# A change to a kernel

A Trainium2 kernel in raw Bass. Each change is traced through the code before it is run; then its result is given, and at the end why.

## The inputs

The reference program's inputs, by name, type and shape:

~~~text
x: float32 [3125, 256]
src: int32 [50000]
dst: int32 [50000]
edge_weight: float32 [50000]
L0_gnn_eps: float32 []
L0_gnn_W1: float32 [256, 512]
L0_gnn_b1: float32 [512]
L0_gnn_g1: float32 [512]
L0_gnn_beta1: float32 [512]
L0_gnn_W2: float32 [512, 1024]
L0_gnn_b2: float32 [1024]
L0_gnn_g2: float32 [1024]
L0_gnn_beta2: float32 [1024]
L0_gnn_W3: float32 [1024, 512]
L0_gnn_b3: float32 [512]
L0_gnn_g3: float32 [512]
L0_gnn_beta3: float32 [512]
L0_gnn_W4: float32 [512, 256]
L0_gnn_b4: float32 [256]
L0_ffn_router_w1: float32 [256, 128]
L0_ffn_router_b1: float32 [128]
L0_ffn_router_w2: float32 [128, 6]
L0_ffn_router_b2: float32 [6]
L0_ffn_expert_w1: float32 [6, 256, 256]
L0_ffn_expert_b1: float32 [6, 256]
L0_ffn_expert_w2: float32 [6, 256, 256]
L0_ffn_expert_b2: float32 [6, 256]
L0_ffn_expert_w3: float32 [6, 256, 256]
L0_ffn_expert_b3: float32 [6, 256]
L1_gnn_kernel: float32 [256, 256]
L1_gnn_bias: float32 [256]
L1_ffn_attention_mask: float32 [8, 1, 1, 128]
L1_ffn_wr: float32 [256, 1]
L1_ffn_br: float32 [1]
L1_ffn_w1: float32 [256, 1024]
L1_ffn_b1: float32 [1024]
L1_ffn_w2: float32 [1024, 256]
L1_ffn_b2: float32 [256]
L2_gnn_W1l: float32 [512, 256]
L2_gnn_b1: float32 [512]
L2_gnn_W1r: float32 [512, 256]
L2_gnn_W2l: float32 [256, 512]
L2_gnn_b2: float32 [256]
L2_gnn_W2r: float32 [256, 512]
L2_ffn_W_gat: float32 [256, 16]
L2_ffn_att_src: float32 [4, 4]
L2_ffn_att_dst: float32 [4, 4]
L2_ffn_b_gat: float32 [16]
L2_ffn_ln_gamma: float32 [16]
L2_ffn_ln_beta: float32 [16]
L2_ffn_W1: float32 [4, 256, 512]
L2_ffn_b1: float32 [4, 512]
L2_ffn_W2: float32 [4, 512, 256]
L2_ffn_b2: float32 [4, 256]
L2_ffn_edge_index: int32 [2, 32768]
L3_gnn_W: float32 [256, 256]
L3_gnn_b: float32 [256]
L3_ffn_gate_w: float32 [256, 16]
L3_ffn_gate_b: float32 [16]
L3_ffn_w1: float32 [16, 256, 512]
L3_ffn_b1: float32 [16, 512]
L3_ffn_w2: float32 [16, 512, 256]
L3_ffn_b2: float32 [16, 256]
L3_ffn_gamma: float32 [256]
L3_ffn_beta: float32 [256]
~~~

## The kernel

This version passes the check below. Parts that the changes do not touch are left out, as marked.

~~~python
from contextlib import ExitStack
import numpy as np
import concourse.bass as bass
import concourse.mybir as mybir
F32 = mybir.dt.float32
I32 = mybir.dt.int32
U32 = mybir.dt.uint32
ALU = mybir.AluOpType
ACT = mybir.ActivationFunctionType
AX = mybir.AxisListType
N = 3125
P = 125
NT = N // P
D = 256
DK = D // 128
LANES = 128
# ... lines 17 to 34 left out
Y_AT = 0
ACC_AT = Y_AT + NT * D
LATER_AT = ACC_AT + NT * D
WEIGHTS_AT = LATER_AT + 2304
YT_AT = WEIGHTS_AT + 4096
X_AT = YT_AT + DK * N
TMP_AT = X_AT + NT * D
# ... lines 42 to 44 left out
REC_AT = ARENA - 2 * REC_MAIN - REC_GAT
EARLY_AT = REC_AT - (LANES + T_MAIN)
class Steps:
    def __init__(self, eng, sem):
        self.eng, self.sem, self.n, self.turn = eng, sem, 0, 0
# ... lines 50 to 52 left out
    def then(self, ins):
        self.done(ins)
        self.eng.wait_ge(self.sem, self.turn + self.n)
# ... lines 56 to 58 left out
    def lag(self, ins, behind):
        self.done(ins)
        self.eng.wait_ge(self.sem, self.turn + self.n - behind)
    def all(self):
        self.eng.wait_ge(self.sem, self.turn + self.n)
    def enter(self, i, each):
        self.first, self.each, self.turn = self.n, each, i * each
    def leave(self, turns):
        assert self.n == self.first + self.each, (self.n - self.first, self.each)
        self.n, self.turn = self.first + self.each * turns, 0
# ... lines 69 to 92 left out
    def sem(self, name):
        self.sems.append(self.nc.alloc_semaphore(f"{self.name}_{name}"))
        return self.sems[-1]
    def psum(self, name, shape, dtype=F32):
# ... lines 97 to 102 left out
    def take(self, *shape, rows=LANES, dtype=None):
        words = int(np.prod(shape))
        assert self.at + words <= self.end, (self.at, words, self.end)
        v = self.t[0:rows, self.at:self.at + words]
        self.at += words
        if dtype is not None:
            v = v.bitcast(dtype)
        if len(shape) == 2:
            v = v.rearrange("p (a b) -> p a b", a=shape[0])
        elif len(shape) == 3:
            v = v.rearrange("p (a b c) -> p a b c", a=shape[0], b=shape[1])
        return v
# ... lines 115 to 126 left out
        "after": sb("after", [LANES, LANES]),
# ... lines 128 to 161 left out
class Scatter:
    def __init__(self, c, a, parts, n_each, table):
        self.dma, self.table, self.parts, self.n_each = c["pool_dma"], table, parts, n_each
# ... lines 165 to 172 left out
    def run(self, ph, pool, turns=None):
        turns = self.turns - self.at if turns is None else turns
        copied = ph.sem("ring_copied")
        counts = ph.sem("ring_turns")
        def turn(i, at, first=False):
            for h in range(2):
                if not first:
                    self.dma.wait(pool, h, at * GROUP)
                of = (at * 2 + h) * GROUP
                pool.tensor_copy(self.rec_ring[:, h, :, :], self.rec[:, bass.ds(of, GROUP), :])
                pool.tensor_copy(self.slot_ring[:, h, :], self.slot[:, bass.ds(of, GROUP)]).then_inc(copied, 1)
                pool.wait_ge(copied, i * 2 + (h + 1))
                pool.sem_inc(counts, 1)
                for j in range(GROUP):
                    pool.indirect_dma_start(
                        self.table,
                        bass.IndirectOffsetOnAxis(ap=self.slot_ring[:, h, j:j + 1].bitcast(U32), axis=0),
                        self.rec_ring[:, h, j, :], None).then_inc(self.dma.sems[h], 16)
        first = 0
        if self.at == 0:
            turn(0, 0, first=True)
            first = 1
# ... lines 195 to 207 left out
def bucket_sort(nc, name, c, arena, key, other, weight, parts, tiles, place_scale, scatter, places, spill=None, beside=None,
                clear=None):
    n_each = key.shape[0] // parts
    table, rec, slot_i = scatter.table, scatter.rec, scatter.slot
# ... lines 212 to 226 left out
    first = a.take(NT)
    cmp = shared[0:1, 0:NT * tiles].rearrange("p (t b) -> p t b", b=NT)
    place_f = a.take(tiles, rows=1)
    with Phase(nc, name) as ph:
# ... lines 231 to 238 left out
        ps = ph.psum("sums", [LANES, 2, 512])
# ... lines 240 to 258 left out
        def _(dve):
# ... lines 260 to 264 left out
            dve.wait_ge(loaded, 32 if weight is None else 48)
# ... lines 266 to 312 left out
        def _(act):
            act.wait_ge(slots_ready, 1)
            for to, of in zip(spill, (flat(rec), slot_i)):
                act.dma_start(to, of).then_inc(spilled, 16)
            act.wait_ge(spilled, 32)
def degrees(nc, name, c, a, scatter, degree, beside):
# ... lines 319 to 324 left out
    with Phase(nc, name) as ph:
        step, ready, used = (ph.sem(x) for x in ("dve_step", "group_ready", "group_used"))
        ps = ph.psum("deg", [LANES, 512])
# ... lines 328 to 348 left out
        def _(pe):
            pe.sem_inc(used, 2)
            def turn(i, first=False, final=False):
                for h in range(2):
                    pe.wait_ge(ready, i * 2 + (h + 1))
                    for j in range(GROUP):
                        last = pe.matmul(ps[0:P, 0:NT], by_target[:, h, j, :], by_bucket[:, h, j, 0:NT],
                                         start=(first and h == 0 and j == 0), stop=(final and h == 1 and j == GROUP - 1))
                    last.then_inc(used, 1)
# ... lines 358 to 360 left out
            turn(scatter.turns - 1, final=True)
def records(view, table):
    return view, table.rearrange("(t p) c -> p t c", p=LANES)
def load(nc, name, loads):
    with Phase(nc, name) as ph:
# ... lines 366 to 368 left out
        def _(sp):
            for to, of in loads:
                sp.dma_start(to, of).then_inc(s, 16)
            sp.wait_ge(s, 16 * len(loads))
def graph_sum(nc, name, c, arena, rows, rec, places, acc, tiles, weighted, bias=None, arrived=(), table=None):
# ... lines 374 to 378 left out
    with Phase(nc, name) as ph:
# ... lines 380 to 386 left out
        ps = ph.psum("sum", [LANES, 2, 4, D])
# ... lines 388 to 391 left out
        def _(sp):
            if bias is not None:
                sp.dma_start(bias[0], bias[1].unsqueeze(0).to_broadcast([P, D])).then_inc(bias_loaded, 16)
            for s, dmas in arrived:
                sp.wait_ge(s, 16 * dmas)
            if table is not None:
                to, of = records(rec, table)
                for i in range(bodies):
                    turn = slice(i * RING * GROUP, (i + 1) * RING * GROUP)
                    sp.dma_start(to[:, turn, :], of[:, turn, :]).then_inc(loaded, 16)
                    sp.wait_ge(loaded, 16 * i + 16)
        @block.scalar
        def _(act):
            with act.Fori(0, bodies) as i:
                if table is not None:
                    act.wait_ge(loaded, i * 16 + 16)
                for h in range(RING):
                    act.wait_ge(summed, i * QUADS + (2 * h + 2))
                    act.copy(own[:, h, :, :], rec[:, bass.ds((i * RING + h) * GROUP, GROUP), :])\
# ... lines 411 to 439 left out
        def _(dve):
            st = Steps(dve, step)
            dve.sem_inc(freed, 2)
            if bias is None:
                st.then(dve.memset(acc, 0.0))
            else:
                dve.wait_ge(bias_loaded, 16)
                st.then(dve.tensor_copy(acc.rearrange("p (t d) -> p t d", d=D), across(bias[0], NT)))
# ... lines 448 to 458 left out
            def add_group(i, h):
# ... lines 460 to 462 left out
                for q in range(2):
                    dve.wait_ge(summed, i * QUADS + (QUADS + 2 * h + q + 1))
                    for j in range(4):
                        to = acc[:, bass.ds(place[4 * q + j], D)]
# ... lines 467 to 473 left out
                    add_group(i, h)
                    one_hot(i + 1, h)
            st.leave(bodies - 1)
            for h in range(RING):
                add_group(bodies - 1, h)
OUT_BANKS = 4
def quads():
    return [(t, min(4, NT - t)) for t in range(0, NT, 4)]
# ... lines 482 to 488 stand in the diff
        quad_ready = ph.sem("quad_ready")
        transposed = ph.sem("transposed")
        copied = ph.sem("copied")
# ... lines 492 to 498 stand in the diff
            combine.begin(ph, block)
        @block.sync
# ... lines 501 to 506 stand in the diff
                sp.wait_ge(s, 16 * dmas)
            if table is not None:
                rows = table.rearrange("(t p) d -> p t d", p=P)
                for q, (t, n) in enumerate(quads()):
# ... lines 511 to 536 stand in the diff
                act.activation(roots[:, t:t + n], roots[:, t:t + n], ACT.Sqrt).then_inc(rooted, 1)
            def copy(q, t, n):
                for k in range(DK):
                    u = DK * q + k
                    act.wait_ge(transposed, u + 1)
                    act.copy(yt[:, k, t * P:(t + n) * P], ps[:, u % 8, 0:n * P]).then_inc(copied, 1)
            if roots is not None and combine is None:
                act.wait_ge(asked, 1)
                root(0, NT)
            if yt is None:
                return
            for q, (t, n) in enumerate(quads()):
                if combine is not None:
                    act.wait_ge(asked, q + 1)
                    root(t, n)
                    if q:
                        copy(q - 1, *quads()[q - 1])
                else:
                    copy(q, t, n)
            if combine is not None:
                copy(q, t, n)
        if combine is not None:
            combine.finished()
def row_statistics(dve, st, x, stats, mean, root, spare, tiles=range(NT), before=None):
    for t in tiles:
        if before is not None:
            before(t)
        st.done(dve.bn_stats(stats[:, t, :], x[:, t, :]))
    st.all()
    half = D // 2
    lo, hi = tiles[0], tiles[-1] + 1
    stats, mean, root, spare = stats[:, lo:hi, :], mean[:, lo:hi], root[:, lo:hi], spare[:, lo:hi]
    st.then(dve.tensor_tensor(mean, stats[:, :, 1], stats[:, :, 4], ALU.add))
    st.then(dve.tensor_scalar_mul(mean, mean, 0.5))
    st.then(dve.tensor_tensor(spare, stats[:, :, 1], mean, ALU.subtract))
    st.then(dve.tensor_tensor(spare, spare, spare, ALU.mult))
    st.then(dve.tensor_tensor(root, stats[:, :, 2], stats[:, :, 5], ALU.add))
# ... lines 574 to 584 stand in the diff
                st.then(dve.tensor_tensor(xt, xt, acc, ALU.add))
            else:
                st.then(dve.scalar_tensor_tensor(xt, acc, plus[1][:, t:t + 1], xt, ALU.mult, ALU.add))
        def normalize(first, n):
            for t in range(first, first + n):
                last = dve.tensor_scalar(y[:, t, :], x[:, t, :], mean[:, t:t + 1], root[:, t:t + 1],
                                         ALU.subtract, ALU.mult)
            last.then_inc(quad_ready, 1)
        if combine is None:
            row_statistics(dve, st, x, stats, mean, root, spare, before=plus and add).then_inc(asked, 1)
            dve.wait_ge(rooted, 1)
            st.then(dve.reciprocal(root, root))
            for first, n in quads():
                normalize(first, n)
            return
        def later(q, first, n):
            dve.wait_ge(rooted, q + 1)
            st.then(dve.reciprocal(root[:, first:first + n], root[:, first:first + n]))
            normalize(first, n)
        for q, (first, n) in enumerate(quads()):
            row_statistics(dve, st, x, stats, mean, root, spare, range(first, first + n),
# ... lines 606 to 614 stand in the diff
        loaded = ph.sem("weights_loaded")
        multiplied = ph.sem("multiplied")
        written = ph.sem("written")
        free = ph.sem("psum_free")
        counted = ph.sem("stats_done")
        ps = ph.psum("out", [LANES, m, 512])
        block = ph.block()
        beside_work(ph, block, beside)
        @block.sync
        def _(sp):
            for _, w, w_dram in products:
                sp.dma_start(w, w_dram.rearrange("(k p) f -> p k f", p=LANES)).then_inc(loaded, 16)
        @block.tensor
        def _(pe):
            pe.wait_ge(loaded, 16 * len(products) + 16)
            def chunk(n, at, cols):
                for fo in range(m):
                    pe.wait_ge(free, n * m + (fo + 1))
                    parts = [(rhs, w, k) for rhs, w, _ in products for k in range(w.shape[1])]
                    for i, (rhs, w, k) in enumerate(parts):
                        last = pe.matmul(ps[:, fo, 0:cols], w[:, k, fo * LANES:(fo + 1) * LANES],
                                         rhs[:, k, bass.ds(at, cols)], start=(i == 0), stop=(i == len(parts) - 1))
                    last.then_inc(multiplied, 1)
# ... lines 638 to 641 left out
        def _(act):
            with nc.allow_non_contiguous_dma(reason="a column of biases"):
                act.dma_start(bias[0], bias[1].rearrange("(m p) -> p m", p=LANES)).then_inc(loaded, 16)
            act.wait_ge(loaded, 16 * len(products) + 16)
            act.sem_inc(free, m)
            def chunk(n, at, cols):
                for fo in range(m):
                    act.wait_ge(multiplied, n * m + (fo + 1))
                    act.activation(out[:, fo, bass.ds(at, cols)], ps[:, fo, 0:cols], func,
                                   bias=bias[0][:, fo:fo + 1]).then_inc(free, 1)
# ... lines 652 to 655 left out
        def _(dve):
            if stats is None:
# ... lines 658 to 665 left out
def batch_norm_elu(nc, name, a, h, stats, gamma, beta, beside=None, later=()):
# ... lines 667 to 670 left out
    with Phase(nc, name) as ph:
        loaded = ph.sem("loaded")
        step = ph.sem("dve_step")
        asked = ph.sem("root_asked")
        rooted = ph.sem("root_ready")
# ... lines 676 to 682 left out
        def _(sp):
            with nc.allow_non_contiguous_dma(reason="a column of parameters"):
                sp.dma_start(g, gamma.rearrange("(m p) -> p m", p=LANES)).then_inc(loaded, 16)
                sp.dma_start(b, beta.rearrange("(m p) -> p m", p=LANES)).then_inc(loaded, 16)
            for s, to, of in later:
                sp.dma_start(to, of).then_inc(s, 16)
        @block.vector
        def _(dve):
# ... lines 691 to 694 left out
            dve.tensor_scalar_add(scale, mv[:, :, 1], EPS).then_inc(asked, 1)
            dve.wait_ge(rooted, 1)
# ... lines 697 to 706 left out
        def _(act):
            act.wait_ge(asked, 1)
            act.activation(scale, scale, ACT.Sqrt).then_inc(rooted, 1)
            act.wait_ge(scaled, 1)
            for f in range(m):
                if f >= 2:
                    act.wait_ge(freed, f - 1)
                act.activation(e[:, f % 2, :], h[:, f, :], ACT.Exp, bias=shift[:, f:f + 1],
                               scale=scale[:, f:f + 1]).then_inc(act_step, 1)
                act.wait_ge(act_step, f + 1)
                act.activation(h[:, f, :], h[:, f, :], ACT.Relu, bias=shift[:, f:f + 1],
                               scale=scale[:, f:f + 1]).then_inc(split, 1)
def project(nc, name, ht, w, w_dram, out, bias=None, add=False, table=None, arrives={}, later=()):
    with Phase(nc, name) as ph:
        loaded = ph.sem("loaded")
        multiplied = ph.sem("multiplied")
        added = ph.sem("added")
        step = ph.sem("dve_step")
        stored = ph.sem("stored")
        ps = ph.psum("out", [LANES, 8, 512])
        block = ph.block()
        ks = w.shape[1]
        n_loads = 1 + (bias is not None)
        @block.sync
        def _(sp):
            sp.dma_start(w, w_dram.rearrange("(k p) f -> p k f", p=LANES)).then_inc(loaded, 16)
            if bias is not None:
                sp.dma_start(bias[0], bias[1].unsqueeze(0).to_broadcast([P, D])).then_inc(loaded, 16)
            for s, to, of in later:
                sp.dma_start(to, of).then_inc(s, 16)
            if table is not None:
                rows = table.rearrange("(t p) d -> p t d", p=P)
                for t, n in quads():
                    sp.wait_ge(added, t + n)
                    sp.dma_start(rows[:, t:t + n, :], out[:, t:t + n, :]).then_inc(stored, 16)
                sp.wait_ge(stored, 16 * len(quads()))
        @block.tensor
        def _(pe):
            pe.wait_ge(loaded, 16 * n_loads)
            for t in range(NT):
# ... lines 747 to 751 left out
                last.then_inc(multiplied, 1)
        @block.vector
        def _(dve):
            st = Steps(dve, step)
            dve.wait_ge(loaded, 16 * n_loads)
            for t in range(NT):
# ... lines 758 to 762 left out
                dve.wait_ge(multiplied, t + 1)
                if add:
                    dve.tensor_tensor(out[:, t, :], out[:, t, :], ps[0:P, t % 8, 0:D], ALU.add).then_inc(added, 1)
                elif bias is not None:
                    dve.tensor_tensor(out[:, t, :], bias[0], ps[0:P, t % 8, 0:D], ALU.add).then_inc(added, 1)
                else:
                    dve.tensor_copy(out[:, t, :], ps[0:P, t % 8, 0:D]).then_inc(added, 1)
def experts(nc, name, c, a, yt, target, hidden, last_w, gates, bias_gates, last_b, count, func, beside=None):
# ... lines 771 to 793 left out
    with Phase(nc, name) as ph:
        loaded = [ph.sem(f"weights_loaded{h}") for h in range(2)]
        small_loaded = ph.sem("last_bias_loaded")
        multiplied = [ph.sem(f"multiplied{s}") for s in range(stages)]
# ... lines 798 to 806 left out
        banks = [list(range(4))] if stages == 2 else [[0, 1], [2, 3]]
# ... lines 808 to 816 left out
        def _(sp):
            sp.dma_start(lb_sb, last_b).then_inc(small_loaded, 16)
            with sp.Fori(0, turns) as i:
                for h in range(2):
                    e = i * 2 + h
                    sp.wait_ge(multiplied[-1], i * per_turn + (h + 1) * len(pairs))
# ... lines 823 to 833 left out
        def _(pe):
# ... lines 835 to 850 left out
            pe.sem_inc(multiplied[-1], per_turn)
            with pe.Fori(0, turns) as i:
                for h in range(2):
                    pe.wait_ge(loaded[h], i * (16 * n_w) + 16 * n_w)
                    for s, n in order():
                        at, cols = CHUNKS[n]
                        if s < stages - 1:
                            if s > 0:
                                pe.wait_ge(written[s - 1], hid(i, h, n + 1, s - 1) + len(banks[s - 1]))
                            for m in range(units[s]):
# ... lines 861 to 868 left out
                                last.then_inc(multiplied[s], 1)
                        else:
                            pe.wait_ge(written[s - 1], hid(i, h, n + 1, s - 1) + len(banks[s - 1]))
                            ks = widths[-1] // LANES
                            for u, (t, tiles) in enumerate(pairs):
# ... lines 874 to 883 left out
                                last.then_inc(multiplied[s], 1)
        @block.scalar
        def _(act):
            for q, (t, n) in enumerate(quads()):
                act.wait_ge(g_t, q + 1)
                act.copy(gates_t[:, t * P:(t + n) * P], ps_h[0:n_bias, q % 4, 0:n * P]).then_inc(g_c, 1)
            for s in range(stages - 1):
                act.sem_inc(written[s], len(banks[s]))
            with act.Fori(0, turns) as i:
                for h in range(2):
                    act.wait_ge(loaded[h], i * (16 * n_w) + 16 * n_w)
                    for s, n in order():
# ... lines 896 to 898 left out
                        for m in range(units[s]):
                            act.wait_ge(multiplied[s], hid(i, h, n, s) + (m + 1))
                            act.activation(h_sb[s][:, n % 2, m, 0:cols],
                                           ps_h[:, banks[s][m % len(banks[s])], 0:cols], func,
                                           bias=b_sb[s][:, h, m:m + 1]).then_inc(written[s], 1)
        @block.vector
        def _(dve):
# ... lines 906 to 911 left out
            with dve.Fori(0, turns) as i:
# ... lines 913 to 916 left out
                for h in range(2):
                    dve.wait_ge(gate_ready, i * 2 + 2)
                    for u, (t, tiles) in enumerate(pairs):
                        v = h * len(pairs) + u
                        dve.wait_ge(multiplied[-1], i * per_turn + (per_turn + v + 1))
# ... lines 922 to 932 left out
def send_to_experts(nc, name, c, a, y, one, two, slots, expert_of, table):
# ... lines 934 to 938 left out
    tiles_of, upto, first = a.take(e), a.take(e), a.take(e)
# ... lines 940 to 944 left out
    before = a.take(LANES)
# ... lines 946 to 949 left out
        ps = ph.psum("sums", [LANES, 2, 512])
# ... lines 951 to 1001 left out
def run_experts(nc, name, c, a, table, expert_of, hidden, last, out_table, func):
    e, _, f = hidden[0][0].shape
# ... lines 1004 to 1018 left out
    with Phase(nc, name) as ph:
        weights = [[ph.sem(f"weights{s}_loaded{h}") for h in range(2)] for s in layers]
        last_weights = [ph.sem(f"last_weights_loaded{h}") for h in range(2)]
        rows = [ph.sem(f"rows_loaded{h}") for h in range(2)]
        turned = ph.sem("rows_turned")
        turned_copied = ph.sem("rows_copied")
        multiplied = [ph.sem(f"multiplied{s}") for s in layers]
# ... lines 1026 to 1028 left out
        stored = c["pool_dma"]
# ... lines 1030 to 1036 left out
        def _(sp):
            def load_rows(t, h):
                sp.dma_start(xs[h], rows_in[bass.ds(t, 1)].rearrange("t p s d -> p (t s) d")).then_inc(rows[h], 16)
            def load_tile(t, h, more=True):
                ex = sp.value_load(expert_of[0:1, bass.ds(t, 1)], min_val=0, max_val=e - 1)
                for s in layers:
                    sp.wait_ge(multiplied[s], t * units + units)
                    sp.wait_ge(hidden_written[s], t * units + units)
                    w, b = hidden[s]
                    sp.dma_start(w_sb[s][h], w[bass.ds(ex, 1), :, :].rearrange("e (k p) f -> p (e k) f", p=LANES))\
                      .then_inc(weights[s][h], 16)
                    with nc.allow_non_contiguous_dma(reason="a column of biases"):
                        sp.dma_start(b_sb[s][h], b[bass.ds(ex, 1), :].rearrange("e (m p) -> p (e m)", p=LANES))\
                          .then_inc(weights[s][h], 16)
# ... lines 1051 to 1066 left out
        def _(pe):
            def turn(t, h):
                pe.wait_ge(rows[h], (t - h) * 8 + 16)
                for s in range(2):
                    for k in range(DK):
                        done = pe.transpose(ps_t[:, k, s * LANES:(s + 1) * LANES], xs[h][:, s, k * LANES:(k + 1) * LANES],
                                            c["ident"])
                done.then_inc(turned, 1)
            def layer(s, t, h):
                pe.wait_ge(weights[s][h], (t - h) * 16 + 32)
                if s == 0:
                    pe.wait_ge(turned_copied, t + 1)
                    of = xt[h]
                else:
                    pe.wait_ge(hidden_written[s - 1], t * units + 3 * units)
                    of = hid[s - 1][h]
                for m in range(units):
# ... lines 1084 to 1087 left out
                    done.then_inc(multiplied[s], 1)
# ... lines 1089 to 1172 left out
        self.fetched, self.table, self.slots = c["pool_dma"], table, slots
        self.weights, self.target = (w_one, w_two), target
        self.rows = a.take(RING, 2, D, rows=P)
# ... lines 1176 to 1198 left out
def last_norm(nc, name, a, combine, x, y, gamma, beta, out):
# ... lines 1200 to 1202 left out
    with Phase(nc, name) as ph:
        loaded, step, asked, rooted, ready, stored = (
# ... lines 1205 to 1267 left out
    return (a.take(e, rows=P), a.take(NT, e, rows=P), a.take(NT, e, rows=P), a.take(NT, e, rows=P),
            a.take(NT, rows=P), a.take(NT, rows=P), a.take(NT, rows=P), a.take(NT, rows=P))
def router(nc, name, c, a, src_t, w_dram, b_dram, scores, gates=None, softmax=False, picks=None):
# ... lines 1271 to 1275 left out
    tmp = picks or (best_two_places(a, e) if gates is not None else None)
    with Phase(nc, name) as ph:
        loaded = ph.sem("loaded")
        multiplied = ph.sem("multiplied")
# ... lines 1280 to 1282 left out
        asked = ph.sem("exp_asked")
        answered = ph.sem("exp_done")
        ps = ph.psum("scores", [LANES, 512])
# ... lines 1286 to 1323 left out
def choose_half(nc, name, c, a, scores, gate, chosen, beside=None):
# ... lines 1325 to 1329 left out
    with Phase(nc, name) as ph:
        repeated = ph.sem("scores_repeated")
        turned = ph.sem("quads_turned")
        copied = ph.sem("quads_copied")
        step = ph.sem("dve_step")
        ps = ph.psum("row", [LANES, len(quads()), 512])
# ... lines 1336 to 1362 left out
                st.then(dve.scalar_tensor_tensor(spare[:, lo:hi], row[:, lo:hi], own, c["after"][0:P, 0:P],
                                                 ALU.is_equal, ALU.mult, accum_out=part[:, 2, t:t + 1]))
# ... lines 1365 to 1377 left out
def attention_scores(nc, name, c, arena, src_t, rec, places, w, picks, src_table):
# ... lines 1379 to 1401 left out
    def node_terms():
        with Phase(nc, name + "_terms") as ph:
            loaded, multiplied, step, stored = (ph.sem(x) for x in ("loaded", "multiplied", "dve_step", "stored"))
# ... lines 1405 to 1409 left out
            def _(sp):
# ... lines 1411 to 1416 left out
                sp.wait_ge(stored, 16)
            @block.tensor
            def _(pe):
# ... lines 1420 to 1424 left out
                last.then_inc(multiplied, 1)
            @block.vector
            def _(dve):
                st = Steps(dve, step)
                dve.wait_ge(loaded, 48)
                dve.wait_ge(multiplied, 1)
# ... lines 1431 to 1438 left out
    def maxima():
# ... lines 1440 to 1447 left out
        with Phase(nc, name + "_max") as ph:
# ... lines 1449 to 1472 left out
            def _(act):
# ... lines 1474 to 1479 left out
                def group(i, h, more):
                    g = i * RING + h
                    gathered.wait(act, h, i * GROUP + GROUP)
                    act.copy(edge[:, bass.ds(g * GROUP, GROUP), :], ring[:, h, :, 0:ROW]).then_inc(kept, 1)
                    act.wait_ge(missed, g + 1)
                    for q in range(2):
                        u = 2 * h + q
                        act.wait_ge(turned, i * units + (units + u + 1 - MASKS))
                        for x in range(by_act):
                            for j in range(quad):
                                last = act.activation(masked[:, u % MASKS, j, x * P:(x + 1) * P],
                                                      miss[:, h, quad * q + j, :], ACT.Identity, scale=-BIG,
                                                      bias=ring[:, h, quad * q + j, 16 + x:17 + x])
# ... lines 1493 to 1504 left out
            def _(dve):
                st = Steps(dve, step)
                def mark(i, h):
                    dve.wait_ge(act_masked, i * units + (2 * h + 2))
                    of = rec[:, bass.ds((i * RING + h) * GROUP, GROUP), 1]
                    dve.tensor_tensor(miss[:, h, :, :], over(of, P), across(c["lane"][:, 0:P], GROUP),
                                      ALU.not_equal).then_inc(missed, 1)
                def mask(i, h, q):
# ... lines 1513 to 1516 left out
                    of = slice(quad * q, quad * (q + 1))
# ... lines 1518 to 1537 left out
                def turn(i, more):
                    for u in range(units):
                        if u % 2 == 0:
                            if u + 4 < units:
                                mark(i, u // 2 + 2)
                            elif more:
                                mark(i + 1, u // 2 + 2 - RING)
                        if u + 2 < units:
                            mask(i, (u + 2) // 2, u % 2)
                        elif more:
                            mask(i + 1, 0, u % 2)
                        reduce(i, u // 2, u % 2)
# ... lines 1550 to 1573 left out
    def target_terms():
        rest = Arena(arena, a.at, YT_AT).take(NT, DST_ROW, rows=P)
        with Phase(nc, name + "_targets") as ph:
            step, asked, answered = (ph.sem(x) for x in ("dve_step", "exp_asked", "exp_done"))
            block = ph.block()
            @block.vector
            def _(dve):
# ... lines 1581 to 1598 left out
                dve.sem_inc(asked, 1)
# ... lines 1600 to 1605 left out
            def _(act):
                act.wait_ge(asked, 1)
                act.activation(self_e, self_e, ACT.Exp).then_inc(answered, 1)
    def target_rows():
# ... lines 1610 to 1614 left out
        with Phase(nc, name + "_rows") as ph:
            hot_ready = ph.sem("hot_ready")
            turned = ph.sem("groups_turned")
            copied = ph.sem("groups_copied")
            multiplied = ph.sem("groups_multiplied")
            taken = ph.sem("groups_taken")
# ... lines 1621 to 1624 left out
            def _(dve):
# ... lines 1626 to 1629 left out
                def take(i, h):
                    g = i * RING + h
                    dve.wait_ge(multiplied, g + 1)
                    dve.tensor_reduce(edge_dst[:, bass.ds(g * GROUP, GROUP), :],
                                      ps[:, h % 2, 0:GROUP * STRIDE].rearrange("p (g x w) -> p g w x", g=GROUP, x=PARTS),
                                      AX.X, ALU.add).then_inc(taken, 1)
                dve.sem_inc(taken, 2)
# ... lines 1637 to 1645 left out
            def _(act):
                with act.Fori(0, bodies) as i:
                    for h in range(RING):
                        g = i * RING + h
                        act.wait_ge(turned, g + (RING + 1))
                        act.copy(hot_t[:, h % 2, :, :], ps_t[0:P, h % 2, :, :]).then_inc(copied, 1)
            @block.tensor
            def _(pe):
                pe.sem_inc(turned, RING)
                def turn(g, h):
                    pe.wait_ge(hot_ready, g + 1)
                    for j in range(GROUP):
                        last = pe.transpose(ps_t[0:P, h % 2, j, :], hot_b[:, h, j, :], ident_b)
                    last.then_inc(turned, 1)
                def multiply(g, h):
                    _, place = nc.values_load_multi_w_load_instructions(
                        places[0:1, bass.ds(g * GROUP, GROUP)], engines=(mybir.EngineType.PE,),
                        min_val=0, max_val=(NT - 1) * STRIDE)
                    pe.wait_ge(copied, g + 1)
                    pe.wait_ge(taken, g + 1)
                    for j in range(GROUP):
                        last = pe.matmul(ps[:, h % 2, j * STRIDE:(j + 1) * STRIDE], hot_t[:, h % 2, j, :],
                                         flat(target_parts)[:, bass.ds(place[j], STRIDE)], start=True, stop=True)
                    last.then_inc(multiplied, 1)
# ... lines 1670 to 1679 left out
    def edge_weights():
        with Phase(nc, name + "_edges") as ph:
            step, asked, answered = (ph.sem(x) for x in ("dve_step", "exp_asked", "exp_done"))
            block = ph.block()
            @block.vector
            def _(dve):
# ... lines 1686 to 1691 left out
                dve.sem_inc(asked, 1)
# ... lines 1693 to 1698 left out
            def _(act):
                act.wait_ge(asked, 1)
                act.activation(weight, weight, ACT.Exp).then_inc(answered, 1)
    def edge_sums():
        with Phase(nc, name + "_sum") as ph:
# ... lines 1704 to 1710 left out
            def _(dve):
                st = Steps(dve, step)
                st.ahead(ACCS)
                def one_hot(i, h):
                    dve.wait_ge(summed, i * RING + (h + 1))
                    of = rec[:, bass.ds((i * RING + h) * GROUP, GROUP), :]
# ... lines 1717 to 1752 left out
    def finish():
# ... lines 1754 to 1761 left out
        with Phase(nc, name + "_norm") as ph:
            loaded, step, asked, rooted, e_asked, e_done = (
# ... lines 1764 to 1766 left out
            def _(sp):
                for i, n in enumerate(("b_gat", "ln_gamma", "ln_beta")):
                    sp.dma_start(par[:, i, :], w[n].unsqueeze(0).to_broadcast([P, k])).then_inc(loaded, 16)
            @block.vector
            def _(dve):
# ... lines 1772 to 1788 left out
                dve.sem_inc(asked, 1)
                dve.wait_ge(rooted, 1)
# ... lines 1791 to 1798 left out
            def _(act):
                act.wait_ge(asked, 1)
                act.activation(root, root, ACT.Sqrt).then_inc(rooted, 1)
# ... lines 1802 to 1810 left out
def residual_layers(nc, w, out):
# ... lines 1812 to 1816 left out
    rows = [dram(f"rows{i}", (N, D)) for i in range(5)]
# ... lines 1818 to 1820 left out
    with ExitStack() as ctx:
        arena = ctx.enter_context(nc.sbuf_tensor("arena", [LANES, ARENA], F32))[:, :]
        sb = lambda name, shape, dt=F32: ctx.enter_context(nc.sbuf_tensor(name, shape, dt))[:, :]
# ... lines 1824 to 1840 left out
        def node(at, rows=P):
            return arena[0:rows, at:at + NT * D].rearrange("p (t d) -> p t d", d=D)
        x, y, acc = node(X_AT), node(Y_AT), node(ACC_AT)
        yt = arena[:, YT_AT:YT_AT + DK * N].rearrange("p (k n) -> p k n", k=DK)
        rec = Arena(arena, REC_AT)
        rec_dst, rec_src, rec_gat = rec.take(T_MAIN, 4), rec.take(T_MAIN, 4), rec.take(T_GAT, 4)
        tmp = lambda: Arena(arena, TMP_AT, REC_AT)
        x_view = w["x"].rearrange("(t p) d -> p t d", p=P)
        eps1 = sb("one_plus_eps", [P, 1])
        layer_norm(nc, "L0g_norm", c, arena, x, y, None, rows[0],
                   loads=[(x, x_view), (eps1, w["L0_gnn_eps"].unsqueeze(0).to_broadcast([P, 1]))],
                   beside=(scatter_dst, 4))
        degrees(nc, "degrees", c, Arena(arena, TMP_AT, EARLY_AT), scatter_dst, degree, (scatter_dst, None))
        graph_sum(nc, "L0g_sum", c, arena, rows[0], rec_dst, at_dst, flat(acc), T_MAIN, False,
                  table=by_dst)
        def mix(dve, st, quad_ready, asked, rooted):
            st.then(dve.tensor_scalar_add(eps1, eps1, 1.0))
            for t, n in quads():
                dve.scalar_tensor_tensor(y[:, t:t + n, :], y[:, t:t + n, :], eps1, acc[:, t:t + n, :],
                                         ALU.mult, ALU.add).then_inc(quad_ready, 1)
        to_features(nc, "L0g_mix", c, arena, y, yt, mix)
# ... lines 1862 to 1867 left out
        x_parts = [(t, end, ctx.enter_context(nc.semaphore(f"residual_loaded{t}")))
# ... lines 1869 to 1872 left out
        for i, (src, h, ws) in enumerate(((yt, h1, w1), (h1, h2, w2), (h2, h3, w3)), 1):
# ... lines 1874 to 1876 left out
            batch_norm_elu(nc, f"L0g_bn{i}", Arena(arena, {1: X_AT, 2: Y_AT, 3: TMP_AT}[i]), h, stats[:, 0:m, :],
                           w[f"L0_gnn_g{i}"], w[f"L0_gnn_beta{i}"], beside=(scatter_src, turns[i][1]),
                           later=[(s, x[:, t:end, :], x_view[:, t:end, :]) for t, end, s in x_parts] if i == 3 else ())
        row_bias = sb("row_bias", [P, D])
        scatter_gat.place(Arena(arena, LATER_AT, WEIGHTS_AT))
        project(nc, "L0g_out", h3, w4, w["L0_gnn_W4"], x, (row_bias, w["L0_gnn_b4"]), add=True,
                arrives={t: s for t, _, s in x_parts},
                later=[(records_loaded, *records(rec_dst, by_dst)), (records_loaded, *records(rec_src, by_src)),
# ... lines 1885 to 1893 left out
        layer_norm(nc, "L0f_norm", c, arena, x, y, yt, arrived=[(records_loaded, 2), (gat_loaded, 2)])
        a = tmp()
        picks = best_two_places(a, 6)
        _, one, two, _, _, _, w_two, w_one = picks
        at = a.at
        scores = a.take(NT, 6, rows=P)
        rh = a.take(1, N)
        wr = a.take(2, LANES)
        dense(nc, "L0f_hidden", [(yt, wr, w["L0_ffn_router_w1"])], (small[:, 0:1], w["L0_ffn_router_b1"]), rh, ACT.Relu)
        spare = Arena(arena, WEIGHTS_AT, YT_AT)
        router(nc, "L0f_router", c, spare, rh, w["L0_ffn_router_w2"], w["L0_ffn_router_b2"], scores, softmax=True,
               picks=picks)
        a.at = at
        combine = sparse_experts(
# ... lines 1908 to 1916 stand in the diff
        a = tmp()
        scores, gate2, gate1 = a.take(NT, 1, rows=P), a.take(NT, 2, rows=P), a.take(NT, 1, rows=P)
        at = a.at
        router(nc, "L1f_router", c, a, yt, w["L1_ffn_wr"], w["L1_ffn_br"], scores)
        a.at = at
        choose_half(nc, "L1f_choose", c, a, flat(scores), flat(gate1), max(1, int(0.5 * N)) - 1,
                    beside=(scatter_gat, 5))
        add_gates(nc, "L1f_gates", x, y, gate1, gate2)
        a.at = at
        hidden_w, hidden_b, out_w = w["L1_ffn_w1"], w["L1_ffn_b1"], w["L1_ffn_w2"]
        experts(nc, "L1f", c, a, yt, x, [(hidden_w, hidden_b)], out_w, gate2, gate1, w["L1_ffn_b2"].unsqueeze(0), 2,
                ACT.Gelu_apprx_tanh, beside=(scatter_gat, None))
        layer_norm(nc, "L2g_norm", c, arena, x, y, yt, rows[2], later=[(rec_gat_loaded, *records(rec_gat, by_gat))])
        graph_sum(nc, "L2g_sum1", c, arena, rows[2], rec_dst, at_dst, flat(acc), T_MAIN, False,
                  arrived=[(rec_gat_loaded, 1)])
        inv = sb("inverse_degree", [P, NT])
        inverse(nc, "L2g_inverse", degree, inv, lambda dve: dve.tensor_scalar_max(inv, degree, 1.0))
        agg_t = arena[:, Y_AT:Y_AT + DK * N].rearrange("p (k n) -> p k n", k=DK)
        def mean(dve, st, quad_ready, asked, rooted):
            for t, n in quads():
                dve.tensor_tensor(acc[:, t:t + n, :], acc[:, t:t + n, :], over(inv[:, t:t + n], D),
                                  ALU.mult).then_inc(quad_ready, 1)
        to_features(nc, "L2g_mean", c, arena, acc, agg_t, mean)
        a = tmp()
# ... lines 1941 to 1943 left out
        dense(nc, "L2g_hidden", [(agg_t, w1l, w["L2_gnn_W1l"]), (yt, w1r, w["L2_gnn_W1r"])],
              (small[:, 0:4], w["L2_gnn_b1"]), ht, ACT.Relu)
        project(nc, "L2g_rows", ht, w2l, w["L2_gnn_W2l"], acc, table=rows[3])
        project(nc, "L2g_own", ht, w2r, w["L2_gnn_W2r"], x, (row_bias, w["L2_gnn_b2"]), add=True)
        graph_sum(nc, "L2g_sum2", c, arena, rows[3], rec_dst, at_dst, flat(acc), T_MAIN, False)
        layer_norm(nc, "L2f_norm", c, arena, x, y, yt, plus=(acc, inv))
        picks_at = sb("gat_picks", [P, GE + 3 * NT * GE + 4 * NT])
        picks = best_two_places(Arena(picks_at, 0, picks_at.shape[1]), GE)
        _, one, two, _, _, _, w_two, w_one = picks
        attention_scores(nc, "L2f_gat", c, arena, yt, rec_gat, at_gat,
                         {n: w["L2_ffn_" + n] for n in ("W_gat", "att_src", "att_dst", "b_gat", "ln_gamma", "ln_beta")},
                         picks, src_table)
# ... lines 1956 to 1964 stand in the diff
        a = tmp()
        picks = best_two_places(a, 16)
        _, one, two, _, _, _, w_two, w_one = picks
        at = a.at
        scores = a.take(NT, 16, rows=P)
        router(nc, "L3f_router", c, a, yt, w["L3_ffn_gate_w"], w["L3_ffn_gate_b"], scores, picks=picks)
        a.at = at
        combine = sparse_experts("L3f", 16, a, Arena(arena, LATER_AT, YT_AT), one, two, w_one, w_two, y,
                                 [(w["L3_ffn_w1"], w["L3_ffn_b1"])], (w["L3_ffn_w2"], w["L3_ffn_b2"]), ACT.Relu)
        last_norm(nc, "L3f_last", a, combine, x, y, w["L3_ffn_gamma"], w["L3_ffn_beta"], out)
# ... lines 1975 to 1982 left out
def inverse(nc, name, degree, inv, first):
    with Phase(nc, name) as ph:
# ... lines 1985 to 1987 left out
        def _(dve):
            st = Steps(dve, step)
            st.then(first(dve))
            dve.reciprocal(inv, inv)
def kernel(**inputs):
# ... lines 1993 to 1996 left out
    for name in ("L2_gnn_W1l", "L2_gnn_W1r", "L2_gnn_W2l", "L2_gnn_W2r", "L3_gnn_W"):
# ... lines 1998 to 2011 left out
~~~

## The check

Each version is built for the chip and then run in the instruction-level simulator with its race detector on. The run must end, and the outputs must be finite and agree with the reference within bounds. A version can fail by a data race, a semaphore race, a deadlock, NaN or inf, wrong values, a read of memory that it has not written, or a refusal by the build. The simulator fills memory that was never written with NaN and refuses most reads of bytes that still belong to an earlier tile.

## Change 1, to the kernel above

~~~diff
--- before.py
+++ after.py
@@ -482,7 +482,7 @@
 def flat(ap):
     return ap.rearrange("p a b -> p (a b)")
 def to_features(nc, name, c, arena, y, yt, prepare, table=None, loads=(), roots=None, beside=None, later=(), arrived=(),
-                combine=None):
+                combine=None, product=None):
     with Phase(nc, name) as ph:
         loaded = ph.sem("loaded")
         step = ph.sem("dve_step")
@@ -492,7 +492,9 @@
         stored = ph.sem("stored")
         asked = ph.sem("root_asked")
         rooted = ph.sem("root_ready")
+        weights, multiplied, taken = (ph.sem(s) for s in ("weights_loaded", "multiplied", "products_taken"))
         ps = ph.psum("t", [LANES, 8, 512])
+        banks = 8 if product is None else 4
         block = ph.block()
         beside_work(ph, block, beside)
         if combine is not None:
@@ -501,6 +503,11 @@
         def _(sp):
             for to, of in loads:
                 sp.dma_start(to, of).then_inc(loaded, 16)
+            if product is not None:
+                w, w_dram, bias, out, out_table = product
+                sp.dma_start(w, w_dram.rearrange("(k p) f -> p k f", p=LANES)).then_inc(weights, 16)
+                if bias is not None:
+                    sp.dma_start(bias[0], bias[1].unsqueeze(0).to_broadcast([P, D])).then_inc(weights, 16)
             for s, to, of in later:
                 sp.dma_start(to, of).then_inc(s, 16)
             for s, dmas in arrived:
@@ -511,26 +518,63 @@
                     sp.wait_ge(quad_ready, q + 1)
                     sp.dma_start(rows[:, t:t + n, :], y[:, t:t + n, :]).then_inc(stored, 16)
                 sp.wait_ge(stored, 16 * len(quads()))
+            if product is not None:
+                rows = out_table.rearrange("(t p) d -> p t d", p=P)
+                for t, n in quads():
+                    sp.wait_ge(taken, t + n)
+                    sp.dma_start(rows[:, t:t + n, :], out[:, t:t + n, :]).then_inc(stored, 16)
+                sp.wait_ge(stored, 16 * len(quads()))
         @block.vector
         def _(dve):
             st = Steps(dve, step)
             if loads:
                 dve.wait_ge(loaded, 16 * len(loads))
-            prepare(dve, st, quad_ready, asked, rooted)
+            if product is None:
+                prepare(dve, st, quad_ready, asked, rooted)
+                return
+            _, _, bias, out, _ = product
+            dve.wait_ge(weights, 16 + 16 * (bias is not None))
+            def take(first, n):
+                for t in range(first, first + n):
+                    dve.wait_ge(multiplied, t + 1)
+                    of = ps[0:P, 4 + t % 4, 0:D]
+                    if bias is None:
+                        dve.tensor_copy(out[:, t, :], of).then_inc(taken, 1)
+                    else:
+                        dve.tensor_tensor(out[:, t, :], bias[0], of, ALU.add).then_inc(taken, 1)
+            prepare(dve, st, quad_ready, asked, rooted, take)
         @block.tensor
         def _(pe):
             if yt is None:
                 return
-            for q, (t, n) in enumerate(quads()):
+            def turn(q, t, n):
                 pe.wait_ge(quad_ready, q + 1)
                 for k in range(DK):
                     u = DK * q + k
-                    if u >= 8:
-                        pe.wait_ge(copied, u - 7)
+                    if u >= banks:
+                        pe.wait_ge(copied, u + 1 - banks)
                     for j in range(n):
-                        last = pe.transpose(ps[:, u % 8, j * P:(j + 1) * P],
+                        last = pe.transpose(ps[:, u % banks, j * P:(j + 1) * P],
                                             y[:, t + j, k * LANES:(k + 1) * LANES], c["ident"][0:P, 0:P])
                     last.then_inc(transposed, 1)
+            def multiply(q, first, n):
+                w = product[0]
+                pe.wait_ge(copied, DK * q + DK)
+                for t in range(first, first + n):
+                    if t >= 4:
+                        pe.wait_ge(taken, t - 3)
+                    for k in range(DK):
+                        last = pe.matmul(ps[0:P, 4 + t % 4, 0:D], yt[:, k, t * P:(t + 1) * P], w[:, k, :],
+                                         start=(k == 0), stop=(k == DK - 1))
+                    last.then_inc(multiplied, 1)
+            if product is not None:
+                pe.wait_ge(weights, 16 + 16 * (product[2] is not None))
+            for q, (t, n) in enumerate(quads()):
+                turn(q, t, n)
+                if product is not None and q:
+                    multiply(q - 1, *quads()[q - 1])
+            if product is not None:
+                multiply(q, t, n)
         @block.scalar
         def _(act):
             def root(t, n):
@@ -574,11 +618,11 @@
     st.then(dve.scalar_tensor_tensor(root, root, 1.0 / (2 * half), spare, ALU.mult, ALU.add))
     return dve.tensor_scalar_add(root, root, EPS)
 def layer_norm(nc, name, c, arena, x, y, yt, table=None, loads=(), beside=None, plus=None, later=(), arrived=(),
-               combine=None, a=None):
+               combine=None, a=None, product=None):
     a = a or Arena(arena, TMP_AT)
     stats = a.take(NT, 6, rows=P)
     mean, root, spare = (a.take(NT, rows=P) for _ in range(3))
-    def prepare(dve, st, quad_ready, asked, rooted):
+    def prepare(dve, st, quad_ready, asked, rooted, take=None):
         def add(t):
             xt, acc = x[:, t, :], plus[0][:, t, :]
             if plus[1] is None:
@@ -606,9 +650,14 @@
                            lambda t: combine.add(dve, t)).then_inc(asked, 1)
             if q:
                 later(q - 1, *quads()[q - 1])
+            if take is not None and q >= 2:
+                take(*quads()[q - 2])
         later(q, *quads()[q])
+        if take is not None:
+            take(*quads()[q - 1])
+            take(*quads()[q])
     to_features(nc, name, c, arena, y, yt, prepare, table, loads, roots=root, beside=beside,
-                later=later, arrived=arrived, combine=combine)
+                later=later, arrived=arrived, combine=combine, product=product)
 def dense(nc, name, products, bias, out, func, stats=None, beside=None):
     m = out.shape[1]
     with Phase(nc, name) as ph:
@@ -1908,9 +1957,9 @@
             "L0f", 6, a, Arena(arena, WEIGHTS_AT, YT_AT), one, two, w_one, w_two, x,
             [(w["L0_ffn_expert_w1"], w["L0_ffn_expert_b1"]), (w["L0_ffn_expert_w2"], w["L0_ffn_expert_b2"])],
             (w["L0_ffn_expert_w3"], w["L0_ffn_expert_b3"]), ACT.Relu)
-        layer_norm(nc, "L1g_norm", c, arena, x, y, yt, combine=combine, a=a)
-        wk = tmp().take(2, D)
-        project(nc, "L1g_rows", yt, wk, w["L1_gnn_kernel"], acc, table=rows[1])
+        wk = a.take(2, D)
+        layer_norm(nc, "L1g_norm", c, arena, x, y, yt, combine=combine, a=a,
+                   product=(wk, w["L1_gnn_kernel"], None, acc, rows[1]))
         graph_sum(nc, "L1g_sum", c, arena, rows[1], rec_src, at_src, flat(acc), T_MAIN, True,
                   bias=(row_bias, w["L1_gnn_bias"]))
         layer_norm(nc, "L1f_norm", c, arena, x, y, yt, plus=(acc, None))
@@ -1956,9 +2005,9 @@
         a = tmp()
         combine = sparse_experts("L2f", GE, a, Arena(arena, LATER_AT, YT_AT), one, two, w_one, w_two, x,
                                  [(w["L2_ffn_W1"], w["L2_ffn_b1"])], (w["L2_ffn_W2"], w["L2_ffn_b2"]), ACT.Gelu)
-        layer_norm(nc, "L3g_norm", c, arena, x, y, yt, combine=combine, a=a)
-        wk = tmp().take(2, D)
-        project(nc, "L3g_rows", yt, wk, w["L3_gnn_W"], acc, (row_bias, w["L3_gnn_b"]), table=rows[4])
+        wk = a.take(2, D)
+        layer_norm(nc, "L3g_norm", c, arena, x, y, yt, combine=combine, a=a,
+                   product=(wk, w["L3_gnn_W"], (row_bias, w["L3_gnn_b"]), acc, rows[4]))
         graph_sum(nc, "L3g_sum", c, arena, rows[4], rec_dst, at_dst, flat(acc), T_MAIN, False)
         inverse(nc, "L3g_inverse", degree, inv, lambda dve: dve.tensor_scalar_add(inv, degree, 1.0))
         layer_norm(nc, "L3f_norm", c, arena, x, y, yt, plus=(acc, inv))
~~~

### Trace

1. The hunks in order.
- `to_features` gains `product=None`.
- New semaphores `weights`, `multiplied`, `taken`; `banks = 8 if product is None else 4`. PSUM `ps` stays `[LANES, 8, 512]`, eight banks of 2 KiB.
- sync loads `w` and an optional bias, and later stores `out` quad by quad on `taken`.
- vector gets `take`, which reads `ps[0:P, 4 + t % 4, 0:D]` into `out`.
- tensor: `turn` transposes into `ps[:, u % banks, ...]` and waits on `copied`; `multiply` writes `ps[0:P, 4 + t % 4, 0:D]`.
- `layer_norm` interleaves `take` behind `later`, lagging two quads.
- Call sites L1g_norm and L3g_norm: `wk = a.take(2, D)` replaces `tmp().take(2, D)`, and `project` is removed.

2. Space for `wk`: 512 words taken from `a` before `layer_norm` takes its own statistics from the same `a`. The bump pointer keeps them apart, and `take` asserts the end. sync writes `wk`, and PE reads it after `pe.wait_ge(weights, 16 + 16 * (product[2] is not None))`: 16 with one load, 32 with two. All loads on that semaphore are counted in full, so the wait means both landed. The vector wait on the same total covers `bias[0]`.

3. Waits removed with `project`: its weight load, its `multiplied` and its `added` waits. Replacements are `weights`, `multiplied` and `taken`. `stored` has no other user here because `table` is None at both sites, so `sp.wait_ge(stored, 16 * len(quads()))` counts seven stores, 112. NT is 25, and `quads()` gives six quads of 4 and one of 1, seven in all. Consistent.

4. Can the engines wait in a cycle? PE runs turn(0), turn(1), multiply(0), turn(2), multiply(1), and so on. multiply(1) at t=4 needs `taken` >= 1, from take(0), which vector issues in its q=2 pass after `later(1)`. take(0) needs `multiplied` up to 4, from multiply(0), which needs `copied` >= 2. Scalar's copy(0) runs in its q=1 pass, after `asked` >= 2. Vector's next statistics do not depend on later matmuls. At the end, take(5) needs multiply(5), which follows turn(6); turn(6) needs `quad_ready` 7 from `later(6)`, issued before take(5). No cycle appears.

5. Are product banks reused safely between PE and vector? Matmul t=4 writes bank 4 after `taken` >= 1, the increment carried by the vector instruction that read bank 4 for t=0. For t=24 the wait is 21, so tile 20 has been read from bank 4. This reuse is closed by `pe.wait_ge(taken, t - 3)`.

6. Matmul shapes: stationary `yt[:, k, t*P:(t+1)*P]` is 128 by 125, moving `w[:, k, :]` is 128 by 256, and output is 125 by 256 fp32, 1 KiB inside one bank. `start` at k=0 and `stop` at k=1, and groups run one after another on PE. Transposes use other banks, so the clearing of written-bits over a bank does not touch an open group. Vector's `tensor_tensor` has one PSUM input and one SBUF input, which is legal.

7. Do transposes and their reader agree on the bank? With `product` set, `turn` writes `ps[:, u % banks, ...]` with banks = 4. The reader is scalar's `copy`, which no hunk touches: `act.copy(yt[:, k, t * P:(t + n) * P], ps[:, u % 8, 0:n * P]).then_inc(copied, 1)`. By u:
- u = 0, 1, 2, 3: written to banks 0..3, read from banks 0..3. Agreement.
- u = 4, 5 (quad 2): written to banks 0, 1, read from banks 4, 5.
- u = 6, 7 (quad 3): written to 2, 3, read from 6, 7.
- u = 8..11: both sides use 0..3 again.
- u = 12, 13 (quad 6): written to 0, 1, read from 4, 5.
The copy therefore takes product banks for quads 2, 3 and 6.

8. What does bank 4 hold at the copy for u=4? The copy waits `transposed` >= 5. PE issued multiply(0) before turn(2), and the Trainium skill's TensorE page says matmuls start and complete in program order, so tile 0's product is in bank 4, on partitions 0..124 and columns 0..255. The copy reads all 128 partitions and columns 0..499. Columns 256..499 of bank 4 are written by nothing in this phase: transposes stay in banks 0..3, and matmuls, now or later, write only `0:D`. Partitions 125..127 have no product either. So the read covers bytes left by an earlier phase's PSUM tensor or never written, on every schedule.

9. Is bank 4 also raced? After turn(2), multiply(1) waits `copied` >= 4, met once quad 1 is copied, and `taken` >= 1, met by take(0). Neither waits for the u=4 copy, whose increment makes `copied` 5. The t=4 matmul into bank 4 is unordered with scalar's read of bank 4. The PSUM page counts a TensorE write and a ScalarE read on one bank and quadrant as a collision. Scalar's read becomes ready when u=4's transposes finish, while PE still has u=5's transposes before matmul t=4, so the read tends to start first.

10. If neither were reported, `yt` for quad 2 would hold product values and leftovers instead of transposed rows. multiply(2) would then give wrong rows in `acc`, so finite wrong values or NaN would follow.

11. Other callers, with `product` None: banks = 8, and `copied` >= u + 1 - 8 = u - 7, the old wait. `prepare` is called with five arguments as before, so `mix` and `mean` keep their signatures.

12. Weighing. The waits, space and shapes hold; the unedited `u % 8` in `copy` is the fault, first met in L1g_norm at u=4. Two things follow from it: a read of 244 columns that no instruction of this phase writes, certain in any order, and an unordered PE write to the same bank just after. The stale read is expected to come first, with the bank race as the close alternative, depending on which the checker reports.

Verdict before the run: it reads memory that it has not written, or goes out of bounds (chance of passing: 3 in 100).

### Result

The version read memory that it had not written, or went out of bounds.

~~~text
RuntimeError: Attempt to read data for psum tensor L1g_norm_t (id: 20) accessed memory that's potentially conflicting with
  - L0f_norm_t (line 97, 
~~~

## Trying a fix

Steps 7 and 8 found this fault. The read of `L1g_norm_t`, id 20, is scalar's `u % 8` copy of bank 4, whose tail still belongs to `L0f_norm_t`. Line 97 goes with that earlier tensor; the message is cut there. The copy must follow `banks`.

~~~diff
--- before.py
+++ after.py
@@ -584,5 +584,5 @@
                     u = DK * q + k
                     act.wait_ge(transposed, u + 1)
-                    act.copy(yt[:, k, t * P:(t + n) * P], ps[:, u % 8, 0:n * P]).then_inc(copied, 1)
+                    act.copy(yt[:, k, t * P:(t + n) * P], ps[:, u % banks, 0:n * P]).then_inc(copied, 1)
             if roots is not None and combine is None:
                 act.wait_ge(asked, 1)
~~~

Scalar now reads the bank that `turn` wrote, and the wait `copied` >= u + 1 - banks guards exactly that bank's reuse. Banks 4 to 7 are left to `multiply` and `take`, so the race of step 9 goes too. Callers without `product` keep eight banks, and no count or space changes. What remains is that `acc`, `wk` or `row_bias` may overlap something the combine uses in left-out lines; the printed arena bounds make that unlikely. Chance of passing: 91 in 100.

The patched version passed the check.

The run confirms that reading `u % banks` ends the refusal, and no second fault showed behind it; the patched version was not run on a chip. The patch cures the fault and gives up nothing: no wait is added, and the products still run beside the transposes. The overlap of `acc`, `wk` or `row_bias` that the forecast feared in left-out lines was a guess, and nothing of it was reported. No other printed reader needs mending.

## Why change 1 failed

The deciding rule is the check's: most reads of bytes that still belong to an earlier tile are refused, and this copy's read is one of them. Before the change, writer and reader both used `u % 8`, and the products ran in a separate phase with a PSUM tensor of their own.

A chip would be harmed (not run): in quads 2 and 3 the code gives `yt` products and leftovers instead of transposed rows, and in quad 6, whose copy reads only columns 0..124, products on partitions 0..124 and leftovers on 125..127. The PSUM page also has no arbitration between PE and ScalarE in one bank and quadrant.

The trace in hindsight. Step 7 decided the case by tabulating writer and reader banks per u, and step 8 turned it into 244 unwritten columns; both hold. The message settles the doubt in step 12: the stale read is reported, not the bank race. The race of step 9 was not reported, and the patched version does not have it, since ScalarE then reads banks 0..3 only in this phase. Step 4's remark on vector's statistics leans on the unseen `combine` body.

To carry over. When a change shrinks or splits a PSUM bank ring, tabulate the bank index at the writer and at every reader, including lines the diff leaves alone, past the first wrap of the smaller ring.
